# A change to a kernel

A Trainium2 kernel in raw Bass. Each change is traced through the code before it is run; then its result is given, and at the end why.

## The inputs

From the reference program:

~~~python
kernel_name = 'mk_vit_tower_d2_tok_img768_r4_1c9512'
~~~

The reference program's inputs, by name, type and shape:

~~~text
x: float32 [16, 3, 96, 96]
L0_tok_W_proj: float32 [192, 768]
L0_tok_b_proj: float32 [192]
L0_attn_gamma: float32 [192]
L0_attn_beta: float32 [192]
L0_attn_w_qkv: float32 [192, 2304]
L0_attn_w_out: float32 [768, 192]
L0_attn_b_out: float32 [192]
L0_ffn_w_in: float32 [1024, 192]
L0_ffn_g_in: float32 [192]
L0_ffn_w_out: float32 [192, 512]
L0_ffn_g_out: float32 [512]
L1_attn_qkv_weight: float32 [576, 192]
L1_attn_q_bias: float32 [192]
L1_attn_v_bias: float32 [192]
L1_attn_proj_weight: float32 [192, 192]
L1_attn_proj_bias: float32 [192]
L1_attn_ttt_lr_weight: float32 [12, 1, 192]
L1_attn_ttt_lr_bias: float32 [12, 1]
L1_attn_ttt_norm_weight: float32 [12, 16]
L1_attn_ttt_norm_bias: float32 [12, 16]
L1_attn_W1: float32 [12, 16, 16]
L1_attn_b1: float32 [12, 1, 16]
L1_ffn_gate_w: float32 [8, 192]
L1_ffn_w13: float32 [8, 1024, 192]
L1_ffn_w2: float32 [8, 192, 512]
L1_ffn_norm_w: float32 [8, 192]
~~~

## The kernel

This version passes the check below. Parts that the changes do not touch are left out, as marked.

~~~python
import math
from contextlib import ExitStack
import numpy as np
import concourse.bass as bass
from concourse import mybir
F32, F16, U32 = mybir.dt.float32, mybir.dt.float16, mybir.dt.uint32
ALU, ACT, AX = mybir.AluOpType, mybir.ActivationFunctionType, mybir.AxisListType
B, NP, D = 16, 36, 192
T = B * NP
CPP = 768
KC = CPP // 128
NT = -(-T // 128)
HF = D // 2
# ... lines 14 to 19 left out
TT = -(-B // G3)
# ... lines 21 to 30 stand in the diff
                  ("tg", D), ("tb", D), ("b1", D)]:
    ROWS[_name] = (_at, _n)
    _at += _n
NROW = _at
def rows_of(i):
    return min(128, T - 128 * i)
def tower(nc, d, out):
    ctx = ExitStack()
    with ctx:
        def sb(name, shape, dt=F32):
            return ctx.enter_context(nc.sbuf_tensor(name, shape, dt))
        def sem(name):
# ... lines 43 to 48 stand in the diff
        Vbd = arenaV[0:72, :].bitcast(F16).rearrange("p (b h y c x) -> p b h y c x", b=B, h=HP, y=2, x=2)
# ... lines 50 to 56 left out
        w13p, w2p = [], []
# ... lines 58 to 64 left out
        def carve(at, *dims, rows=128, dt=F32):
            n = int(np.prod(dims))
            w = n if dt == F32 else (n + 1) // 2
            assert at[0] + w <= A2W, (at, w)
            v = arena[0:rows, at[0]:at[0] + w]
            at[0] += w
            if dt != F32:
                v = v.bitcast(dt)
            if len(dims) == 2:
                v = v.rearrange("p (a b) -> p a b", a=dims[0])
            if len(dims) == 3:
                v = v.rearrange("p (a b c) -> p a b c", a=dims[0], b=dims[1])
            if len(dims) == 4:
                v = v.rearrange("p (a b c e) -> p a b c e", a=dims[0], b=dims[1], c=dims[2])
            return v
        at = [0]
# ... lines 81 to 89 left out
        at = [KC * T]
# ... lines 91 to 97 left out
        at = [0]
# ... lines 99 to 109 left out
        def weight_parts(n, rows=HF):
# ... lines 111 to 115 left out
        at = [0]
        xs = carve(at, NT, D)
        xsp = carve(at, 2, NT, D, dt=F16)
# ... lines 119 to 137 stand in the diff
        xc = sb("xc", [128, NT, D])
        xnT = sb("xnT", [HF, 2, TT * TR])
        xnp = xnT[:, :, :].rearrange("p j n -> p (j n)").bitcast(F16).rearrange("p (x j n) -> p x j n", x=2, j=2)
        rows = sb("rows", [128, NROW])
# ... lines 142 to 145 left out
        nw = sb("nw", [HF, 2, E])
        idf, idh = sb("idf", [128, 128]), sb("idh", [128, 128], F16)
# ... lines 148 to 153 stand in the diff
        bd = sb("bd", [HF + 1, HF])
        stage_a, stage2 = sb("stage_a", [128, 4 * FH]), sb("stage2", [128, 4, D])
# ... lines 156 to 178 left out
        cws, cwx = sb("cws", [SH, 2, 2]), sb("cwx", [SH, 2, 2, 2])
        warm = sb("warm", [128, 1])
        ones, nmagic = sb("ones", [128, 1]), sb("nmagic", [128, 1])
        kw = sb("kw", [128, NT])
        free = [sem(f"bank{i}_evacuated") for i in range(8)]
        full = [sem(f"bank{i}_filled") for i in range(8)]
        dve_s, act_s, pool_s = sem("dve_step"), sem("act_step"), sem("pool_step")
# ... lines 186 to 191 stand in the diff
        zeroed = sem("zeroed")
        v_stored, vbd_loaded = sem("v_stored"), [sem(f"v_of_pair{p}_loaded") for p in range(PAIRS)]
        exped, rinved, normed, hbias = sem("exped"), sem("rinved"), sem("normed"), sem("hbias")
        x_round, q_ready, yg_done, sq_done, arg2, pow2, y_round, yi_done = (sem(n) for n in (
# ... lines 196 to 203 stand in the diff
        xn_hi, xn_lo, q_hi, k_hi, v_hi, p_hi, p_lo, ao_hi = (sem(n) for n in (
            "xn_hi", "xn_lo", "q_hi", "k_hi", "v_hi", "p_hi", "p_lo", "ao_hi"))
        tt_sq, tt_var, tt_sqrt, tt_sig, tt_g = (sem(n) for n in (
# ... lines 207 to 216 stand in the diff
        def plan(*key, at=None):
            if at is None:
                at = ring[1][ring[0] % len(ring[1])]
                ring[0] += 1
            use[key] = (at, count[at])
            count[at] += 1
# ... lines 223 to 281 left out
        for i in range(NT):
            plan("proj", i)
        plan("logits")
# ... lines 285 to 304 stand in the diff
            b, n = use[key]
            if n:
                eng.wait_ge(free[b], n)
            return bank[b]
        def wait_full(eng, *key):
            b, n = use[key]
            eng.wait_ge(full[b], n + 1)
            return bank[b]
        def wait_evac(eng, *key):
            b, n = use[key]
            eng.wait_ge(free[b], n + 1)
        def fills(ins, *key):
            ins.then_inc(full[use[key][0]], 1)
        def frees(ins, *key):
            ins.then_inc(free[use[key][0]], 1)
        class Steps:
            def __init__(self, eng, s):
                self.eng, self.s, self.n = eng, s, 0
            def do(self, ins):
                ins.then_inc(self.s, 1)
                self.n += 1
            def settle(self):
                if self.n:
                    self.eng.wait_ge(self.s, self.n)
            def then(self, ins):
                self.do(ins)
                self.settle()
        def expert_high(pool, e):
            if e == 0:
# ... lines 334 to 349 stand in the diff
            def load(dst, name, src=None):
                sp.dma_start(dst, d[name] if src is None else src).then_inc(loaded(name), 16)
            for k in range(KC):
                sp.dma_start(xraw[:, k, :], d["xT"][:, k, :]).then_inc(loaded(f"x{k}"), 16)
                sp.dma_start(wpraw[:, k, :], d["wpT"][:, k, :]).then_inc(loaded(f"x{k}"), 16)
# ... lines 355 to 359 left out
                load(wqkvraw[:, :, o:o + AH * AD], name, d["wqkv"][:, :, o:o + AH * AD])
# ... lines 361 to 366 stand in the diff
            load(wa[:], "wa")
            load(wb[:, :, 2 * D:], "lrT")
            for i in range(NT):
                r = rows_of(i)
                wait_evac(sp, "v", i, 0)
                wait_evac(sp, "v", i, 1)
                sp.dma_start(v_scr[128 * i:128 * i + r, :], v_sb[0:r, i].rearrange("p h c x -> p (h c x)")).then_inc(v_stored, 16)
            sp.wait_ge(v_stored, 16 * NT)
            sp.wait_ge(zeroed, 2)
            src = v_scr.rearrange("(b k) (h y n) -> y k b h n", k=NP, h=HP, y=2)
            for b in range(B):
                for y_ in range(2):
                    sp.dma_start(Vbd[NP * y_:NP * y_ + NP, b, :, y_].rearrange("p h c x -> p h (c x)"),
# ... lines 380 to 385 stand in the diff
                sp.dma_start(out[128 * i:128 * i + r, :], h[0:r, i, :]).then_inc(stored, 16)
            sp.wait_ge(stored, 16 * NT)
        @block.tensor
        def _(pe):
            mm, tr = nc.tensor.matmul, nc.tensor.transpose
# ... lines 391 to 550 left out
            for jo in range(2):
                for n in range(2):
                    bk = claim(pe, "Q", jo, n)
                    for m, (a_, w_) in enumerate(PARTS):
                        for j in range(2):
                            ins = mm(bk[0:HF, 0:288], wa16[:, w_, j, HF * jo:HF * jo + HF], xnp[:, a_, j, 288 * n:288 * n + 288],
# ... lines 557 to 563 stand in the diff
                wait_evac(pe, "A", t)
# ... lines 565 to 623 left out
            pe.wait_ge(loaded("gateT"), 16)
# ... lines 625 to 628 left out
                    logits(i - 1)
# ... lines 630 to 650 stand in the diff
                        r = rows_of(i)
                        o = 128 * (i - 3 * c)
# ... lines 653 to 676 stand in the diff
                        for m in range(2):
                            f = o + 128 * (2 * rnd + m)
# ... lines 679 to 722 stand in the diff
            v = nc.vector
            def stats(i, A, c, second=None):
# ... lines 725 to 729 left out
                v.tensor_scalar(arg[0:r, i:i + 1], mv[0:r, i, 1:2], A, c, ALU.mult, ALU.add).then_inc(ln_arg, 1)
# ... lines 731 to 1074 left out
                st_.do(v.max_index(topi[:, i, :], top[:, i, :], lg[:, i, :]))
# ... lines 1076 to 1082 stand in the diff
            st_.settle()
            st_.do(v.tensor_tensor(mk[:], m1[:], m2[:], ALU.add))
            v.tensor_tensor(mk16[:], m1[:], m2[:], ALU.add).then_inc(mk_done, 1)
            for i in range(NT):
                r = rows_of(i)
                dve.wait_ge(xs_hi, i + 1)
                ins = v.tensor_tensor(xsp[0:r, 1, i, :], xs[0:r, i, :], xsp[0:r, 0, i, :], ALU.subtract)
# ... lines 1090 to 1105 stand in the diff
            st_.settle()
# ... lines 1107 to 1180 stand in the diff
                bk = wait_full(dve, "acc", i // 2)
                v.tensor_tensor(h[0:r, i, :], bk[0:r, D * (i % 2):D * (i % 2) + D], h[0:r, i, :], ALU.add).then_inc(fin, 1)
        @block.scalar
        def _(act):
# ... lines 1185 to 1189 left out
            for k in range(KC):
                act.wait_ge(loaded(f"x{k}"), 32)
# ... lines 1192 to 1315 left out
            def k_masked(t):
                bk = wait_full(act, "A", t)
                for b in range(G3):
                    ins = a(Km[:, G3 * t + b, :, 0:HF], bk[0:TR, 0:D].rearrange("p (j n) -> p j n", j=2), ACT.Copy,
                            scale=bmask[:, b:b + 1])
# ... lines 1321 to 1333 left out
            def roots(k):
# ... lines 1335 to 1337 left out
                else:
# ... lines 1339 to 1345 stand in the diff
            rates(0)
# ... lines 1347 to 1358 left out
            rates(1)
# ... lines 1360 to 1373 stand in the diff
                if i == 0:
# ... lines 1375 to 1377 left out
            for i in range(NT):
                r = rows_of(i)
                act.wait_ge(xs_f, i + 1)
                a(xsp[0:r, 0, i, :], xs[0:r, i, :], ACT.Copy).then_inc(xs_hi, 1)
# ... lines 1382 to 1420 stand in the diff
            st_.do(g.memset(nmagic[:], -MAGIC))
# ... lines 1422 to 1466 left out
            g.memset(xnp[:, :, :, T:], 0.0).then_inc(zeroed, 1)
            pool.wait_ge(ln_x, 2 * NT)
            for i in range(NT):
                r = rows_of(i)
                ins = g.tensor_tensor(h[0:r, i, :], h[0:r, i, :], row("pb", r), ALU.add)
                if i < NT - 1:
# ... lines 1473 to 1487 stand in the diff
                both = [x[0:r, :].rearrange("p (x n) -> p x n", x=2)[:, :, i] for x in (rs, arg, half_)]
                g.tensor_tensor(both[0], both[1], both[2], ALU.pow).then_inc(ln_pow, 1)
                if i == 1:
                    wait_full(pool, "proj", NT - 1)
# ... lines 1492 to 1501 stand in the diff
        return c(a.reshape(a.shape[0] // p, p, *a.shape[1:]).swapaxes(0, 1))
    patches = x["x"].reshape(B, 3, 6, 16, 6, 16).transpose(1, 3, 5, 0, 2, 4).reshape(CPP, T)
    rows = [x["L1_attn_v_bias"], x["L0_tok_b_proj"], x["L1_attn_ttt_lr_bias"].reshape(-1), x["L0_attn_b_out"], x["L0_ffn_g_in"],
# ... lines 1505 to 1509 left out
    return {
# ... lines 1511 to 1526 left out
        "nw": tiles(x["L1_ffn_norm_w"].T, HF),
        "w13": c(x["L1_ffn_w13"].transpose(2, 0, 1).reshape(2, HF, E, 2 * FH).transpose(1, 2, 0, 3)),
        "w2": c(x["L1_ffn_w2"].transpose(2, 0, 1).reshape(4, 128, E, D).transpose(1, 2, 0, 3)),
        "idf": np.eye(128, dtype=np.float32),
# ... lines 1531 to 1536 stand in the diff
        "hsel": c((np.arange(D)[:, None] // TD == np.arange(TH)).astype(np.float32).reshape(2, HF, TH).swapaxes(0, 1)),
# ... lines 1538 to 1551 left out
~~~

## The check

Each version is built for the chip and then run in the instruction-level simulator with its race detector on. The run must end, and the outputs must be finite and agree with the reference within bounds. A version can fail by a data race, a semaphore race, a deadlock, NaN or inf, wrong values, a read of memory that it has not written, or a refusal by the build. The simulator fills memory that was never written with NaN and refuses most reads of bytes that still belong to an earlier tile.

## Change 1, to the kernel above

~~~diff
--- before.py
+++ after.py
@@ -21,10 +21,13 @@
 TR = G3 * NP
 E, CAP = 8, int(math.ceil(1.25 * 2 * T / 8))
 SH = CAP // 2
+LATE = (E - 2, E - 1)
+SLOTS = (E - len(LATE)) * CAP
 KCOLS = ((0, T // 2), (T // 2, T))
 QCOLS = ((0, T // 2 + 64 - NP), (T // 2 + 64 - NP, T))
 PARTS = ((0, 0), (0, 1), (1, 0))
 MAGIC = 12582912.0
+TABLES = ("tri", "iota", "iota8", "slot", "rowbase", "spare", "early", "tid", "bmask", "hsel", "bd")
 ROWS = {}
 _at = 0
 for _name, _n in [("vb", D), ("b_proj", D), ("lrb", TH), ("b_out", D), ("g_in", D), ("g_out", FH), ("pb", D),
@@ -43,6 +46,8 @@
             return ctx.enter_context(nc.semaphore(name))
         bank = [ctx.enter_context(nc.psum_tensor(f"bank{i}", [128, 512], F32)) for i in range(8)]
         v_scr = nc.dram_tensor("v_scratch", (T, AH * 2 * AD), F16).ap()
+        x_scr = nc.dram_tensor("x_scratch", (T + 1, D), F32).ap()
+        y_scr = nc.dram_tensor("y_scratch", (SLOTS + 128, D), F32).ap()
         V_W, K_W, WQKV_W = B * HP * 128, HP * B * 72, 2 * 3 * AH * AD
         arenaV = sb("arena_v", [128, V_W])
         arenaK = sb("arena_k", [128, K_W + WQKV_W])
@@ -119,19 +124,28 @@
         oh = carve(at, 2, NT, CAP, dt=F16)
         ohT = carve(at, 2, 2, T, rows=SH, dt=F16)
         posb = carve(at, T, rows=SH, dt=F16)
-        zf = carve(at, 2, CAP, rows=HF)
-        zp = carve(at, 2, 2, CAP, rows=HF, dt=F16)
+        zp2 = [carve(at, 2, 2, CAP, rows=HF, dt=F16) for _ in range(2)]
         sgm = carve(at, 2, 2 * CAP)
         actf = carve(at, 4, CAP)
-        actp = carve(at, 2, 4, CAP, dt=F16)
-        yp = carve(at, 2, 2, D, rows=SH, dt=F16)
+        actp2 = [carve(at, 2, 4, CAP, dt=F16) for _ in range(2)]
+        yp2 = [carve(at, 2, 2, D, rows=SH, dt=F16) for _ in range(2)]
         yf = carve(at, 2, D, rows=SH)
+        ys = carve(at, 2, 2 * D, rows=SH)
+        zr = carve(at, E - 1, 2 * D, rows=SH)
+        gat = arenaV[:, 0:2 * NT * D].rearrange("p (x i d) -> p x i d", x=2, i=NT)
         lg = carve(at, NT, E)
         top, topf = carve(at, NT, 8), carve(at, NT, 8)
         topi = carve(at, NT, 8).bitcast(U32)
-        m1, m2, mk = carve(at, NT, E), carve(at, NT, E), carve(at, NT, E)
+        mm2, mt2, mk = carve(at, 2, NT, E), carve(at, 2, NT, E), carve(at, NT, E)
+        m1, m2 = mm2[:, 0], mm2[:, 1]
+        wm1, wm2 = carve(at, NT, E), carve(at, NT, E)
         mk16, pos16 = carve(at, NT, E, dt=F16), carve(at, NT, E, dt=F16)
         posf, cw, kp = carve(at, NT, E), carve(at, NT, E), carve(at, NT, E)
+        row_at, fits = carve(at, NT, E), carve(at, NT, E)
+        dsum = carve(at, 2, NT)
+        get_at = carve(at, 2, NT).bitcast(U32)
+        ohc, tok16 = carve(at, 2, NT, CAP, dt=F16), carve(at, 2, NT, E, dt=F16)
+        tok_at = carve(at, 2, E, rows=SH).bitcast(U32)
         cwp = carve(at, NT, E, 2, dt=F16)
         wts = carve(at, NT, 4)
         h = sb("h", [128, NT, D])
@@ -148,6 +162,9 @@
         tri, ones16 = sb("tri", [128, 128], F16), sb("ones16", [128, 128], F16)
         iota = sb("iota", [128, CAP], F16)
         iota8 = sb("iota8", [128, E])
+        rowbase, early = sb("rowbase", [128, E]), sb("early", [128, E])
+        spare, tid = sb("spare", [128, 1]), sb("tid", [128, NT])
+        zero = sb("zero", [128, D])
         slot = sb("slot", [SH, 2])
         bmask = sb("bmask", [TR, G3])
         hsel = sb("hsel", [HF, 2, TH])
@@ -186,6 +203,7 @@
         ln_arg, ln_pow, ln_x = sem("ln_arg"), sem("ln_pow"), sem("ln_x")
         ld = {}
         def loaded(name):
+            name = "tables" if name in TABLES else name
             if name not in ld:
                 ld[name] = sem(f"loaded_{name}")
             return ld[name]
@@ -196,8 +214,7 @@
             "xi_rounded", "xi_quantised", "y_times_g", "ysq_done", "y_arg", "y_pow", "y_rounded", "yi_quantised"))
         wq_part, wq_sum, wq_done = sem("weight_sums"), sem("weights_rounded"), sem("weights_quantised")
         bdw1_done = sem("bdw1_done")
-        ehi_loaded = [sem(f"expert{e}_hi_loaded") for e in range(E)]
-        elo_loaded = [sem(f"expert{e}_lo_loaded") for e in range(E)]
+        expert_loaded = [sem(f"expert{e}_loaded") for e in range(E)]
         negated = sem("expert_hi_negated")
         x_hi, x_lo, wv_hi, wv_lo, wqk_hi, wqk_lo, wo_hi, wo_lo = (sem(n) for n in (
             "patch_hi", "patch_lo", "wv_hi", "wv_lo", "wqk_hi", "wqk_lo", "wo_hi", "wo_lo"))
@@ -207,10 +224,14 @@
             "ttt_square", "ttt_var", "ttt_sqrt", "ttt_sigmoid", "ttt_grad"))
         tw_hi, tw_lo, x1_hi = (sem(n) for n in ("ttt_weight_hi", "ttt_weight_lo", "ttt_x_hi"))
         z_squared, e_done, o_done = (sem(n) for n in ("ttt_z_squared", "ttt_rstd_spread", "ttt_out"))
-        mk_done, pos_done, lam, ex1, cw_done, xs_f, xs_hi, xs_done = (sem(n) for n in (
-            "mask_done", "pos_done", "logit_gap", "gap_exp", "cw_done", "xs_scaled", "xs_hi", "xs_lo"))
-        oh_done, oht_done, z_done, acth, act_done, yp_done, moe_combined = (sem(n) for n in (
-            "onehot", "onehotT", "z_split", "act_hi", "act_lo", "y_split", "moe_combined"))
+        mk_done, lam, ex1, cw_done, xs_f, xs_hi, xs_done = (sem(n) for n in (
+            "mask_done", "logit_gap", "gap_exp", "cw_done", "xs_scaled", "xs_hi", "xs_lo"))
+        oh_done, oht_done, z_hi, act_hi, act_lo, yp_done = (sem(n) for n in (
+            "onehot", "onehotT", "z_hi", "act_hi", "act_lo", "y_split"))
+        cleared, placed, x_stored, gathered, picked, tok_done, get_done = (sem(n) for n in (
+            "scratch_cleared", "zero_made", "x_rows_stored", "rows_gathered", "choices_onehot", "tokens_marked", "get_index"))
+        zr_loaded = [sem(f"rows_of_expert{e}_loaded") for e in range(E)]
+        y_stored = [sem(f"y_of_expert{e}_stored") for e in range(E)]
         fin, stored = sem("output_ready"), sem("output_stored")
         use, count = {}, [0] * 8
         ring = [0, list(range(8))]
@@ -285,20 +306,26 @@
         for i in range(NT):
             plan("x2T", i)
         plan("pos")
-        ring = [0, [3, 4, 5, 6, 7]]
-        for b in range(3):
-            plan("acc", b, at=b)
+        ring = [0, list(range(8))]
+        plan("z", 0)
+        plan("tok")
         for s in range(E + 1):
-            if s < E:
-                plan("posb", s, 0)
-                plan("posb", s, 1)
-                plan("z", s)
-            if s >= 1:
-                plan("y", s - 1)
             if s < E:
                 for r in range(2):
                     plan("g", s, r)
                     plan("u", s, r)
+            if s == 0:
+                plan("y", 0)
+            if s + 1 < E:
+                plan("z", s + 1)
+                if s + 1 in LATE:
+                    plan("posb", s + 1, 0)
+                    plan("posb", s + 1, 1)
+            if s >= 2:
+                plan("y", s - 1)
+        others = [b for b in range(8) if b != use[("y", E - 1)][0]]
+        for b in range(3):
+            plan("acc", b, at=others[b])
         def at_bank(*key):
             return bank[use[key][0]]
         def claim(eng, *key):
@@ -334,16 +361,16 @@
                 wait_full(pool, "PV", PAIRS - 1)
             if e == E - 1:
                 wait_full(pool, "proj", NT - 1)
-            nc.gpsimd.dma_start(w13p[e][:, 0], d["w13"][:, e]).then_inc(ehi_loaded[e], 16)
-            nc.gpsimd.dma_start(w2p[e][:, 0], d["w2"][:, e]).then_inc(ehi_loaded[e], 16)
+            nc.gpsimd.dma_start(w13p[e][:, 0], d["w13"][:, e]).then_inc(expert_loaded[e], 16)
+            nc.gpsimd.dma_start(w2p[e][:, 0], d["w2"][:, e]).then_inc(expert_loaded[e], 16)
         def negate_high(act, e):
-            act.wait_ge(ehi_loaded[e], 32)
+            act.wait_ge(expert_loaded[e], 32)
             nc.scalar.activation(w13p[e][:, 1], w13p[e][:, 0], ACT.Copy, scale=-1.0).then_inc(negated, 1)
             nc.scalar.activation(w2p[e][:, 1], w2p[e][:, 0], ACT.Copy, scale=-1.0).then_inc(negated, 1)
         def expert_low(pool, e):
             pool.wait_ge(negated, 2 * e + 2)
-            nc.gpsimd.dma_start(w13p[e][:, 1], d["w13"][:, e], accum_op=ALU.add).then_inc(elo_loaded[e], 16)
-            nc.gpsimd.dma_start(w2p[e][:, 1], d["w2"][:, e], accum_op=ALU.add).then_inc(elo_loaded[e], 16)
+            nc.gpsimd.dma_start(w13p[e][:, 1], d["w13"][:, e], accum_op=ALU.add).then_inc(expert_loaded[e], 16)
+            nc.gpsimd.dma_start(w2p[e][:, 1], d["w2"][:, e], accum_op=ALU.add).then_inc(expert_loaded[e], 16)
         block = ctx.enter_context(nc.Block())
         @block.sync
         def _(sp):
@@ -361,6 +388,7 @@
             load(stage13, "w_in")
             load(stage2[:], "w_out2")
             for name, t in [("tri", tri), ("iota", iota), ("iota8", iota8), ("slot", slot),
+                            ("rowbase", rowbase), ("spare", spare), ("early", early), ("tid", tid),
                             ("bmask", bmask), ("hsel", hsel), ("bd", bd), ("nw", nw), ("wvT", wb[:, :, D:2 * D]),
                             ("wkn", wkn), ("w1s", w1s), ("wpj", wpj), ("gateT", gateT)]:
                 load(t if name == "wvT" else t[:], name)
@@ -380,6 +408,18 @@
                                  src[y_, :, b]).then_inc(vbd_loaded[b // 2], 16)
             wait_full(sp, "q", HP - 1, 1)
             load(woraw, "woT")
+            sp.wait_ge(placed, 1)
+            sp.dma_start(x_scr[T:, :], zero[0:1, :]).then_inc(cleared, 16)
+            sp.dma_start(y_scr[SLOTS:, :], zero[:, :]).then_inc(cleared, 16)
+            for i in range(NT):
+                r = rows_of(i)
+                sp.wait_ge(xs_f, i + 1)
+                sp.dma_start(x_scr[128 * i:128 * i + r, :], xs[0:r, i, :]).then_inc(x_stored, 16)
+            for e in range(E):
+                if e not in LATE:
+                    wait_evac(sp, "y", e)
+                    sp.dma_start(y_scr[CAP * e:CAP * e + CAP, :].rearrange("(k p) d -> p k d", k=2),
+                                 ys[:, e % 2].rearrange("p (k d) -> p k d", k=2)).then_inc(y_stored[e], 16)
             for i in range(NT):
                 r = rows_of(i)
                 sp.wait_ge(fin, i + 1)
@@ -557,7 +597,7 @@
                                      start=m + j == 0, stop=m == 2 and j == 1)
                     fills(ins, "Q", jo, n)
             ttt_linear(1)
-            pe.wait_ge(loaded("hsel"), 16)
+            pe.wait_ge(loaded("tables"), 16 * len(TABLES))
             pe.wait_ge(zeroed, 4)
             def weight_gradient(t):
                 pe.wait_ge(tt_g, t // 3 + 1)
@@ -630,21 +670,55 @@
             logits(NT - 1)
             bk = claim(pe, "pos")
             pe.wait_ge(mk_done, 1)
-            pe.wait_ge(loaded("tri"), 16)
+            pe.wait_ge(loaded("tables"), 16 * len(TABLES))
             for i in range(NT):
                 r = rows_of(i)
                 for k in range(i + 1):
                     ins = mm(bk[0:r, E * i:E * i + E], (tri if k == i else ones16)[0:rows_of(k), 0:r],
                              mk16[0:rows_of(k), k, :], start=k == 0, stop=k == i)
             fills(ins, "pos")
-            for b in range(3):
-                bk = claim(pe, "acc", b)
-                r, n = (128, 2 * D) if b < 2 else (T - 512, D)
-                mm(bk[0:r, 0:n], tri[:, 0:1].broadcast_to([128, r]), tri[:, 0:1].broadcast_to([128, n]), start=True, stop=False)
-            pe.wait_ge(xs_done, 1)
-            pe.wait_ge(cw_done, 1)
-            pe.wait_ge(pos_done, 1)
-            def dispatch(e):
+            def rows_transposed(e):
+                pe.wait_ge(zr_loaded[e], 32)
+                bk = claim(pe, "z", e)
+                for j in range(2):
+                    for k in range(2):
+                        ins = tr(bk[0:HF, CAP * j + SH * k:CAP * j + SH * k + SH],
+                                 zr[:, e - 1, D * k + HF * j:D * k + HF * j + HF], idf[0:SH, 0:SH])
+                if e not in LATE:
+                    fills(ins, "z", e)
+            def rows_selected(e):
+                pe.wait_ge(xs_done, 1)
+                pe.wait_ge(oh_done, 1)
+                bk = claim(pe, "z", e)
+                for j in range(2):
+                    for i in range(NT):
+                        r = rows_of(i)
+                        for x in range(2):
+                            ins = mm(bk[0:HF, CAP * j:CAP * j + CAP], xsp[0:r, x, i, HF * j:HF * j + HF],
+                                     oh[0:r, 0, i, :], start=i == 0 and x == 0, stop=i == NT - 1 and x == 1)
+                fills(ins, "z", e)
+            def tokens_of_slots():
+                pe.wait_ge(picked, 1)
+                pe.wait_ge(tok_done, 1)
+                bk = claim(pe, "tok")
+                for s in range(2):
+                    for x in range(2):
+                        for i in range(NT):
+                            r = rows_of(i)
+                            ins = mm(bk[0:SH, E * s:E * s + E], ohc[0:r, x, i, SH * s:SH * s + SH], tok16[0:r, x, i, :],
+                                     start=x == 0 and i == 0, stop=x == 1 and i == NT - 1)
+                fills(ins, "tok")
+            def slot_weights(e):
+                n = LATE.index(e)
+                pe.wait_ge(oh_done, 2 + n)
+                pe.wait_ge(cw_done, 1)
+                bk = at_bank("z", e)
+                for s in range(2):
+                    for i in range(NT):
+                        r = rows_of(i)
+                        ins = mm(bk[0:SH, 2 * CAP + 2 * s:2 * CAP + 2 * s + 2], oh[0:r, 1 - n, i, SH * s:SH * s + SH],
+                                 cwp[0:r, i, e, :], start=i == 0, stop=i == NT - 1)
+                fills(ins, "z", e)
                 for c in range(2):
                     bk = claim(pe, "posb", e, c)
                     for i in ((0, 1, 2), (3, 4))[c]:
@@ -653,24 +727,9 @@
                         ins = mm(bk[0:SH, o:o + r], pos16[0:r, i, e:e + 1].broadcast_to([r, SH]), idh[0:r, 0:r],
                                  start=True, stop=True)
                     fills(ins, "posb", e, c)
-                bk = claim(pe, "z", e)
-                pe.wait_ge(oh_done, e + 1)
-                for j in range(2):
-                    for i in range(NT):
-                        r = rows_of(i)
-                        for x in range(2):
-                            ins = mm(bk[0:HF, CAP * j:CAP * j + CAP], xsp[0:r, x, i, HF * j:HF * j + HF],
-                                     oh[0:r, e % 2, i, :], start=i == 0 and x == 0, stop=i == NT - 1 and x == 1)
-                for s in range(2):
-                    for i in range(NT):
-                        r = rows_of(i)
-                        ins = mm(bk[0:SH, 2 * CAP + 2 * s:2 * CAP + 2 * s + 2], oh[0:r, e % 2, i, SH * s:SH * s + SH],
-                                 cwp[0:r, i, e, :], start=i == 0, stop=i == NT - 1)
-                fills(ins, "z", e)
             def up_gate(e):
-                pe.wait_ge(z_done, e + 1)
-                pe.wait_ge(ehi_loaded[e], 32)
-                pe.wait_ge(elo_loaded[e], 32)
+                wait_evac(pe, "z", e)
+                pe.wait_ge(expert_loaded[e], 64)
                 for rnd in range(2):
                     for key, o in (("g", 0), ("u", FH)):
                         bk = claim(pe, key, e, rnd)
@@ -679,44 +738,52 @@
                             n = 0
                             for wx, zx in ((0, 0), (0, 1), (1, 0)):
                                 for j in range(2):
-                                    ins = mm(bk[:, CAP * m:CAP * m + CAP], w13p[e][:, wx, j, f:f + 128], zp[:, zx, j, :],
+                                    ins = mm(bk[:, CAP * m:CAP * m + CAP], w13p[e][:, wx, j, f:f + 128], zp2[e % 2][:, zx, j, :],
                                              start=n == 0, stop=n == 5)
                                     n += 1
                         fills(ins, key, e, rnd)
             def down(e):
-                pe.wait_ge(act_done, e + 1)
+                pe.wait_ge(act_lo, e + 1)
                 bk = claim(pe, "y", e)
                 for s in range(2):
                     n = 0
                     for m in range(4):
                         for wx, ax in ((0, 0), (0, 1), (1, 0)):
-                            ins = mm(bk[0:SH, D * s:D * s + D], actp[:, ax, m, SH * s:SH * s + SH], w2p[e][:, wx, m, :],
+                            ins = mm(bk[0:SH, D * s:D * s + D], actp2[e % 2][:, ax, m, SH * s:SH * s + SH], w2p[e][:, wx, m, :],
                                      start=n == 0, stop=n == 11)
                             n += 1
                 fills(ins, "y", e)
             def combine(e):
-                pe.wait_ge(yp_done, e + 1)
-                pe.wait_ge(oht_done, e + 1)
+                pe.wait_ge(yp_done, LATE.index(e) + 1)
+                pe.wait_ge(oht_done, LATE.index(e) + 1)
                 for i in range(NT):
                     r = rows_of(i)
                     for s in range(2):
                         for x in range(2):
-                            ins = mm(bank[i // 2][0:r, D * (i % 2):D * (i % 2) + D], ohT[:, e % 2, s, 128 * i:128 * i + r],
-                                     yp[:, x, s, :], start=False,
+                            ins = mm(at_bank("acc", i // 2)[0:r, D * (i % 2):D * (i % 2) + D], ohT[:, LATE.index(e), s, 128 * i:128 * i + r],
+                                     yp2[LATE.index(e)][:, x, s, :], start=False,
                                      stop=e == E - 1 and s == 1 and x == 1 and (i % 2 == 1 or i == NT - 1))
                     if e == E - 1 and (i % 2 == 1 or i == NT - 1):
                         fills(ins, "acc", i // 2)
-                if e < E - 1:
-                    ins.then_inc(moe_combined, 1)
+            rows_selected(0)
+            tokens_of_slots()
             for s in range(E + 1):
                 if s < E:
-                    dispatch(s)
-                if s >= 1:
+                    up_gate(s)
+                if s == 0:
+                    down(0)
+                if s + 1 < E:
+                    rows_transposed(s + 1)
+                    if s + 1 in LATE:
+                        slot_weights(s + 1)
+                if s >= 2:
                     down(s - 1)
-                if s < E:
-                    up_gate(s)
-                if s >= 1:
-                    combine(s - 1)
+            for b in range(3):
+                bk = claim(pe, "acc", b)
+                r, n = (128, 2 * D) if b < 2 else (T - 512, D)
+                mm(bk[0:r, 0:n], tri[:, 0:1].broadcast_to([128, r]), tri[:, 0:1].broadcast_to([128, n]), start=True, stop=False)
+            for e in LATE:
+                combine(e)
         @block.vector
         def _(dve):
             st_ = Steps(dve, dve_s)
@@ -1076,7 +1143,7 @@
             v.tensor_tensor(wts[:, :, 0], top[:, :, 1], top[:, :, 0], ALU.subtract).then_inc(lam, 1)
             st_.settle()
             st_.then(v.tensor_copy(topf[:], topi[:]))
-            dve.wait_ge(loaded("iota8"), 16)
+            dve.wait_ge(loaded("tables"), 16 * len(TABLES))
             i8 = iota8[:, :].unsqueeze(1).broadcast_to([128, NT, E])
             st_.do(v.tensor_tensor(m1[:], i8, topf[:, :, 0:1].broadcast_to([128, NT, E]), ALU.is_equal))
             st_.do(v.tensor_tensor(m2[:], i8, topf[:, :, 1:2].broadcast_to([128, NT, E]), ALU.is_equal))
@@ -1090,16 +1157,6 @@
                 if i < NT - 1:
                     st_.do(ins)
             ins.then_inc(xs_done, 1)
-            dve.wait_ge(ex1, 1)
-            st_.then(v.tensor_scalar(wts[:, :, 2], wts[:, :, 1], 1.0, None, ALU.add))
-            st_.then(v.reciprocal(wts[:, :, 2], wts[:, :, 2]))
-            st_.then(v.tensor_tensor(wts[:, :, 3], wts[:, :, 1], wts[:, :, 2], ALU.mult))
-            st_.do(v.tensor_tensor(m1[:], m1[:], wts[:, :, 2:3].broadcast_to([128, NT, E]), ALU.mult))
-            st_.do(v.tensor_tensor(m2[:], m2[:], wts[:, :, 3:4].broadcast_to([128, NT, E]), ALU.mult))
-            st_.settle()
-            st_.then(v.tensor_tensor(cw[:], m1[:], m2[:], ALU.add))
-            st_.then(v.tensor_copy(cwp[:, :, :, 0], cw[:]))
-            v.tensor_tensor(cwp[:, :, :, 1], cw[:], cwp[:, :, :, 0], ALU.subtract).then_inc(cw_done, 1)
             bk = wait_full(dve, "pos")
             st_.do(v.tensor_scalar(posf[:, 0:NT - 1, :], bk[:, 0:E * (NT - 1)].rearrange("p (i e) -> p i e", e=E), 1.0, None, ALU.add))
             frees(v.tensor_scalar(posf[0:64, NT - 1, :], bk[0:64, E * (NT - 1):E * NT], 1.0, None, ALU.add), "pos")
@@ -1107,74 +1164,139 @@
             wait_evac(dve, "pos")
             st_.then(v.tensor_tensor(posf[:], posf[:], mk[:], ALU.mult))
             st_.do(v.tensor_scalar(kp[:], posf[:], float(CAP), None, ALU.is_le))
-            st_.do(v.tensor_scalar(posf[:], posf[:], -1.0, None, ALU.add))
-            st_.settle()
-            st_.do(v.tensor_tensor(kp[:], kp[:], cw[:], ALU.mult))
-            v.tensor_copy(pos16[:], posf[:]).then_inc(pos_done, 1)
-            st_.settle()
-            st_.then(v.tensor_reduce(kw[:], kp[:], AX.X, ALU.add))
-            dve.wait_ge(loaded("iota"), 16)
-            dve.wait_ge(loaded("slot"), 16)
-            def onehots(e):
-                if e >= 2:
-                    wait_full(dve, "z", e - 2)
+            st_.then(v.tensor_scalar(posf[:], posf[:], -1.0, None, ALU.add))
+            dve.wait_ge(loaded("tables"), 16 * len(TABLES))
+            def onehots(e, b):
                 for i in range(NT):
                     r = rows_of(i)
-                    ins = v.tensor_scalar(oh[0:r, e % 2, i, :], iota[0:r, :], posf[0:r, i, e:e + 1], None, ALU.is_equal)
+                    ins = v.tensor_scalar(oh[0:r, b, i, :], iota[0:r, :], posf[0:r, i, e:e + 1], None, ALU.is_equal)
                     if i < NT - 1:
                         st_.do(ins)
                 ins.then_inc(oh_done, 1)
             def onehots_t(e):
                 wait_evac(dve, "posb", e, 0)
                 wait_evac(dve, "posb", e, 1)
-                if e >= 2:
-                    dve.wait_ge(moe_combined, e - 1)
-                st_.do(v.tensor_scalar(ohT[:, e % 2, 0, :], posb[:, :], slot[:, 0:1], None, ALU.is_equal))
-                v.tensor_scalar(ohT[:, e % 2, 1, :], posb[:, :], slot[:, 1:2], None, ALU.is_equal).then_inc(oht_done, 1)
-            def z_split(e):
-                wait_evac(dve, "z", e)
-                if e >= 1:
-                    wait_full(dve, "u", e - 1, 1)
-                st_.then(v.tensor_copy(zp[:, 0], zf[:, :, :]))
-                v.tensor_tensor(zp[:, 1], zf[:, :, :], zp[:, 0], ALU.subtract).then_inc(z_done, 1)
-                st_.then(v.tensor_tensor(cws[:, e % 2, :], cwx[:, e % 2, :, 0], cwx[:, e % 2, :, 1], ALU.add))
-            onehots(0)
+                n = LATE.index(e)
+                st_.do(v.tensor_scalar(ohT[:, n, 0, :], posb[:, :], slot[:, 0:1], None, ALU.is_equal))
+                v.tensor_scalar(ohT[:, n, 1, :], posb[:, :], slot[:, 1:2], None, ALU.is_equal).then_inc(oht_done, 1)
+            def z_low(e):
+                bk = wait_full(dve, "z", e)
+                dve.wait_ge(z_hi, e + 1)
+                if e in LATE:
+                    n = LATE.index(e)
+                    st_.do(v.tensor_tensor(cws[:, n, :], cwx[:, n, :, 0], cwx[:, n, :, 1], ALU.add))
+                for j in range(2):
+                    ins = v.scalar_tensor_tensor(out=zp2[e % 2][:, 1, j, :], in0=bk[0:HF, CAP * j:CAP * j + CAP], scalar=nw[:, j, e:e + 1],
+                                                 in1=zp2[e % 2][:, 0, j, :], op0=ALU.mult, op1=ALU.subtract)
+                    if j == 0:
+                        st_.do(ins)
+                frees(ins, "z", e)
+            def activated(e):
+                for rnd in range(2):
+                    bk = wait_full(dve, "u", e, rnd)
+                    wait_evac(dve, "g", e, rnd)
+                    if e >= 1 and rnd == 0:
+                        dve.wait_ge(act_hi, e)
+                        dve.wait_ge(act_lo, e)
+                    frees(v.tensor_tensor(actf[:, 2 * rnd:2 * rnd + 2, :], bk[:, 0:2 * CAP].rearrange("p (m n) -> p m n", m=2),
+                                          sgm[:, rnd, :].rearrange("p (m n) -> p m n", m=2), ALU.mult), "u", e, rnd)
+            def activated_low(e):
+                wait_evac(dve, "u", e, 0)
+                wait_evac(dve, "u", e, 1)
+                dve.wait_ge(act_hi, e + 1)
+                v.tensor_tensor(actp2[e % 2][:, 1], actf[:, :, :], actp2[e % 2][:, 0], ALU.subtract).then_inc(act_lo, 1)
+            def routing_weights():
+                dve.wait_ge(ex1, 1)
+                st_.then(v.tensor_scalar(wts[:, :, 2], wts[:, :, 1], 1.0, None, ALU.add))
+                st_.then(v.reciprocal(wts[:, :, 2], wts[:, :, 2]))
+                st_.then(v.tensor_tensor(wts[:, :, 3], wts[:, :, 1], wts[:, :, 2], ALU.mult))
+                st_.do(v.tensor_tensor(wm1[:], m1[:], wts[:, :, 2:3].broadcast_to([128, NT, E]), ALU.mult))
+                st_.do(v.tensor_tensor(wm2[:], m2[:], wts[:, :, 3:4].broadcast_to([128, NT, E]), ALU.mult))
+                st_.settle()
+                st_.then(v.tensor_tensor(cw[:], wm1[:], wm2[:], ALU.add))
+                st_.do(v.tensor_copy(cwp[:, :, :, 0], cw[:]))
+                st_.do(v.tensor_tensor(kp[:], kp[:], cw[:], ALU.mult))
+                st_.do(v.tensor_copy(pos16[:], posf[:]))
+                st_.settle()
+                v.tensor_tensor(cwp[:, :, :, 1], cw[:], cwp[:, :, :, 0], ALU.subtract).then_inc(cw_done, 1)
+                st_.then(v.tensor_reduce(kw[:], kp[:], AX.X, ALU.add))
+            def choices():
+                v.tensor_tensor(tok16[:], mm2[:], tid[:, :].unsqueeze(1).unsqueeze(3).broadcast_to([128, 2, NT, E]),
+                                ALU.mult).then_inc(tok_done, 1)
+                st_.then(v.tensor_tensor(mt2[:], mm2[:], posf[:].unsqueeze(1).broadcast_to([128, 2, NT, E]), ALU.mult))
+                st_.then(v.tensor_reduce(dsum[:], mt2[:], AX.X, ALU.add))
+                for x in range(2):
+                    for i in range(NT):
+                        r = rows_of(i)
+                        ins = v.tensor_scalar(ohc[0:r, x, i, :], iota[0:r, :], dsum[0:r, x, i:i + 1], None, ALU.is_equal)
+                        if x == 0 or i < NT - 1:
+                            st_.do(ins)
+                ins.then_inc(picked, 1)
+            def token_index():
+                bk = wait_full(dve, "tok")
+                frees(v.tensor_scalar(tok_at[:], bk[0:SH, 0:2 * E].rearrange("p (s e) -> p s e", s=2), float(T), None, ALU.add), "tok")
+            def get_index():
+                st_.do(v.tensor_scalar(fits[:], posf[:], float(CAP), None, ALU.is_lt))
+                st_.then(v.tensor_tensor(row_at[:], posf[:], rowbase[:, :].unsqueeze(1).broadcast_to([128, NT, E]), ALU.add))
+                st_.then(v.tensor_tensor(row_at[:], row_at[:], fits[:], ALU.mult))
+                st_.then(v.tensor_tensor(row_at[:], row_at[:], early[:, :].unsqueeze(1).broadcast_to([128, NT, E]), ALU.mult))
+                st_.then(v.tensor_tensor(mt2[:], mm2[:], row_at[:].unsqueeze(1).broadcast_to([128, 2, NT, E]), ALU.mult))
+                st_.then(v.tensor_reduce(dsum[:], mt2[:], AX.X, ALU.add))
+                v.tensor_scalar(get_at[:], dsum[:], spare[:, 0:1], None, ALU.add).then_inc(get_done, 1)
+            def y_weighed(e):
+                n = LATE.index(e)
+                bk = wait_full(dve, "y", e)
+                if n:
+                    dve.wait_ge(yp_done, n)
+                for k in range(2):
+                    ins = v.tensor_scalar(yf[:, k, :], bk[0:SH, D * k:D * k + D], cws[:, n, k:k + 1], None, ALU.mult)
+                    if k == 0:
+                        st_.do(ins)
+                frees(ins, "y", e)
+                wait_evac(dve, "y", e)
+                st_.then(v.tensor_copy(yp2[n][:, 0], yf[:, :, :]))
+                v.tensor_tensor(yp2[n][:, 1], yf[:, :, :], yp2[n][:, 0], ALU.subtract).then_inc(yp_done, 1)
+            def add_rows(x):
+                for i in range(NT):
+                    r = rows_of(i)
+                    st_.do(v.scalar_tensor_tensor(out=h[0:r, i, :], in0=gat[0:r, x, i, :], scalar=wts[0:r, i, 2 + x:3 + x],
+                                                  in1=h[0:r, i, :], op0=ALU.mult, op1=ALU.add))
+                st_.settle()
+            onehots(0, 0)
+            choices()
+            z_low(0)
+            token_index()
             for s in range(E + 1):
+                if s < E:
+                    activated(s)
+                if s == 0:
+                    activated_low(0)
+                    routing_weights()
+                if s + 1 < E:
+                    z_low(s + 1)
+                if 1 <= s < E:
+                    activated_low(s)
+                if s == 1:
+                    get_index()
                 if s == 2:
                     for i in range(NT):
                         r = rows_of(i)
                         st_.do(v.scalar_tensor_tensor(out=h[0:r, i, :], in0=xc[0:r, i, :], scalar=kw[0:r, i:i + 1],
                                                       in1=h[0:r, i, :], op0=ALU.mult, op1=ALU.add))
-                if s < E:
-                    z_split(s)
-                if s >= 1:
-                    e = s - 1
-                    bk = wait_full(dve, "y", e)
-                    if e >= 1:
-                        dve.wait_ge(moe_combined, e)
-                    for k in range(2):
-                        ins = v.tensor_scalar(yf[:, k, :], bk[0:SH, D * k:D * k + D], cws[:, e % 2, k:k + 1], None, ALU.mult)
-                        if k == 0:
-                            st_.do(ins)
-                    frees(ins, "y", e)
-                    wait_evac(dve, "y", e)
-                    st_.then(v.tensor_copy(yp[:, 0], yf[:, :, :]))
-                    v.tensor_tensor(yp[:, 1], yf[:, :, :], yp[:, 0], ALU.subtract).then_inc(yp_done, 1)
-                if s < E:
-                    onehots_t(s)
-                    if s + 1 < E:
-                        onehots(s + 1)
-                    for rnd in range(2):
-                        bk = wait_full(dve, "u", s, rnd)
-                        wait_evac(dve, "g", s, rnd)
-                        if s >= 1 and rnd == 0:
-                            dve.wait_ge(acth, s)
-                            dve.wait_ge(act_done, s)
-                        frees(v.tensor_tensor(actf[:, 2 * rnd:2 * rnd + 2, :], bk[:, 0:2 * CAP].rearrange("p (m n) -> p m n", m=2),
-                                              sgm[:, rnd, :].rearrange("p (m n) -> p m n", m=2), ALU.mult), "u", s, rnd)
-                    wait_evac(dve, "u", s, 1)
-                    dve.wait_ge(acth, s + 1)
-                    v.tensor_tensor(actp[:, 1], actf[:, :, :], actp[:, 0], ALU.subtract).then_inc(act_done, 1)
+                    st_.settle()
+                if s == 3:
+                    onehots(LATE[0], 1)
+                if s == 4:
+                    wait_full(dve, "z", 0)
+                    onehots(LATE[1], 0)
+                if s + 1 in LATE:
+                    onehots_t(s + 1)
+                if s - 1 == LATE[0]:
+                    y_weighed(s - 1)
+            y_weighed(LATE[1])
+            dve.wait_ge(gathered, 16 * 2 * NT)
+            add_rows(0)
+            add_rows(1)
             st_.settle()
             for i in range(NT):
                 r = rows_of(i)
@@ -1339,7 +1461,7 @@
                     wait_evac(act, "var", n)
                 a(hv[1][:, n * 36:n * 36 + 36], hv[0][:, n * 36:n * 36 + 36], ACT.Sqrt).then_inc(tt_sqrt, 1)
             table(ACT.Sqrt)
-            act.wait_ge(loaded("bmask"), 16)
+            act.wait_ge(loaded("tables"), 16 * len(TABLES))
             z_square(0)
             k_masked(0)
             roots(0)
@@ -1360,14 +1482,15 @@
             table(ACT.Sqrt)
             for u in range(3):
                 z_out(u)
+            negate_high(act, 1)
             roots(2)
-            negate_high(act, 1)
             for u in range(3, TT):
                 z_out(u)
             roots(3)
             table(ACT.Exp)
             negate_high(act, 2)
             negate_high(act, 3)
+            negate_high(act, 4)
             for i in range(NT):
                 r = rows_of(i)
                 bk = wait_full(act, "x2T", i)
@@ -1382,39 +1505,60 @@
             act.wait_ge(lam, 1)
             a(wts[:, :, 1], wts[:, :, 0], ACT.Exp).then_inc(ex1, 1)
             table(ACT.Silu)
-            negate_high(act, 4)
+            def z_high(e):
+                bk = wait_full(act, "z", e)
+                if e >= 2:
+                    wait_full(act, "u", e - 2, 1)
+                if e in LATE:
+                    st_.do(a(cwx[:, LATE.index(e)], bk[0:SH, 2 * CAP:2 * CAP + 4].rearrange("p (s x) -> p s x", s=2), ACT.Copy))
+                st_.do(a(zp2[e % 2][:, 0, 0, :], bk[0:HF, 0:CAP], ACT.Copy, scale=nw[:, 0, e:e + 1]))
+                a(zp2[e % 2][:, 0, 1, :], bk[0:HF, CAP:2 * CAP], ACT.Copy, scale=nw[:, 1, e:e + 1]).then_inc(z_hi, 1)
+            def positions(e):
+                if e == LATE[1]:
+                    act.wait_ge(oht_done, 1)
+                for c in range(2):
+                    bk = wait_full(act, "posb", e, c)
+                    n = (384, T - 384)[c]
+                    frees(a(posb[:, 384 * c:384 * c + n], bk[0:SH, 0:n], ACT.Copy), "posb", e, c)
+            def gates(e):
+                for rnd in range(2):
+                    bk = wait_full(act, "g", e, rnd)
+                    if e >= 1:
+                        wait_evac(act, "u", e - 1, rnd)
+                    frees(a(sgm[:, rnd, :], bk[:, 0:2 * CAP], ACT.Silu), "g", e, rnd)
+            def activated_high(e):
+                wait_evac(act, "u", e, 0)
+                wait_evac(act, "u", e, 1)
+                if e >= 2:
+                    wait_full(act, "y", e - 2)
+                a(actp2[e % 2][:, 0], actf[:, :, :], ACT.Copy).then_inc(act_hi, 1)
+            def y_copied(e):
+                bk = wait_full(act, "y", e)
+                if e >= 2:
+                    act.wait_ge(y_stored[e - 2], 16)
+                frees(a(ys[:, e % 2], bk[0:SH, 0:2 * D], ACT.Copy), "y", e)
+            z_high(0)
             for s in range(E):
+                gates(s)
+                if s == 0:
+                    activated_high(0)
+                    y_copied(0)
+                if s + 1 < E:
+                    z_high(s + 1)
+                    if s + 1 in LATE:
+                        positions(s + 1)
                 if s >= 1:
-                    act.wait_ge(oht_done, s)
-                for c in range(2):
-                    bk = wait_full(act, "posb", s, c)
-                    n = (384, T - 384)[c]
-                    frees(a(posb[:, 384 * c:384 * c + n], bk[0:SH, 0:n], ACT.Copy), "posb", s, c)
-                bk = wait_full(act, "z", s)
-                if s >= 1:
-                    act.wait_ge(z_done, s)
-                if s >= 2:
-                    act.wait_ge(yp_done, s - 1)
-                for j in range(2):
-                    st_.do(a(zf[:, j, :], bk[0:HF, CAP * j:CAP * j + CAP], ACT.Copy, scale=nw[:, j, s:s + 1]))
-                frees(a(cwx[:, s % 2], bk[0:SH, 2 * CAP:2 * CAP + 4].rearrange("p (s x) -> p s x", s=2), ACT.Copy), "z", s)
-                if s in (1, 3, 5):
-                    negate_high(act, 5 + s // 2)
-                for rnd in range(2):
-                    bk = wait_full(act, "g", s, rnd)
-                    if s >= 1:
-                        wait_evac(act, "u", s - 1, rnd)
-                    frees(a(sgm[:, rnd, :], bk[:, 0:2 * CAP], ACT.Silu), "g", s, rnd)
-                wait_evac(act, "u", s, 0)
-                wait_evac(act, "u", s, 1)
-                if s >= 1:
-                    wait_full(act, "y", s - 1)
-                a(actp[:, 0], actf[:, :, :], ACT.Copy).then_inc(acth, 1)
+                    activated_high(s)
+                if s >= 2 and s - 1 not in LATE:
+                    y_copied(s - 1)
+                if s < 3:
+                    negate_high(act, 5 + s)
         @block.gpsimd
         def _(pool):
             st_ = Steps(pool, pool_s)
             g = nc.gpsimd
             g.memset(half_[:], -0.5).then_inc(pool_s, 1)
+            g.memset(zero[:], 0.0).then_inc(placed, 1)
             st_.n += 1
             st_.do(g.memset(ones16[:], 1.0))
             st_.do(g.memset(ones[:], 1.0))
@@ -1473,15 +1617,13 @@
                     st_.do(ins)
             ins.then_inc(hbias, 1)
             wait_full(pool, "down", NT - 1)
-            pool.wait_ge(loaded("bmask"), 16)
+            pool.wait_ge(loaded("tables"), 16 * len(TABLES))
             for t in range(TT):
                 st_.do(g.tensor_copy(Km[:, G3 * t:G3 * t + G3, :, HF], bmask[:, :].unsqueeze(2).broadcast_to([TR, G3, 2])))
             st_.do(g.memset(q32[0:HF, :, T:], 0.0))
             st_.settle()
             g.memset(q32[HF:HF + 1, :, :], 1.0).then_inc(zeroed, 1)
             expert_low(pool, 1)
-            expert_low(pool, 2)
-            expert_low(pool, 3)
             for i in range(NT):
                 r = rows_of(i)
                 pool.wait_ge(ln_arg, 3 * NT + i + 1)
@@ -1492,10 +1634,26 @@
                     st_.then(g.memset(lg[:], 0.0))
                     g.memset(posf[:], 0.0).then_inc(zeroed, 1)
             expert_high(pool, E - 1)
-            expert_low(pool, 4)
-            expert_low(pool, 5)
-            expert_low(pool, 6)
-            expert_low(pool, 7)
+            expert_low(pool, 2)
+            expert_low(pool, 3)
+            pool.wait_ge(cleared, 32)
+            pool.wait_ge(x_stored, 16 * NT)
+            wait_evac(pool, "tok")
+            for e in range(1, E):
+                for k in range(2):
+                    nc.gpsimd.indirect_dma_start(zr[:, e - 1, D * k:D * k + D], None, x_scr[:, :],
+                                                 bass.IndirectOffsetOnAxis(ap=tok_at[:, k, e:e + 1], axis=0)).then_inc(zr_loaded[e], 16)
+                if 3 <= e < E - 1:
+                    expert_low(pool, e + 1)
+            pool.wait_ge(get_done, 1)
+            for e in range(E):
+                if e not in LATE:
+                    pool.wait_ge(y_stored[e], 16)
+            for x in range(2):
+                for i in range(NT):
+                    r = rows_of(i)
+                    nc.gpsimd.indirect_dma_start(gat[0:r, x, i, :], None, y_scr[:, :],
+                                                 bass.IndirectOffsetOnAxis(ap=get_at[0:r, x, i:i + 1], axis=0)).then_inc(gathered, 16)
 def laid_out(x):
     c = np.ascontiguousarray
     def tiles(a, p):
@@ -1531,6 +1689,10 @@
         "idh": np.eye(128, dtype=np.float16),
         "tri": np.triu(np.ones((128, 128)), 1).astype(np.float16),
         "iota": c(np.broadcast_to(np.arange(CAP), (128, CAP)).astype(np.float16)),
+        "rowbase": (CAP * np.arange(E)[None, :] - SLOTS - np.arange(128)[:, None]).astype(np.float32),
+        "spare": (SLOTS + np.arange(128)[:, None]).astype(np.float32),
+        "tid": (128 * np.arange(NT)[None, :] + np.arange(128)[:, None] - T).astype(np.float32),
+        "early": c(np.broadcast_to(~np.isin(np.arange(E), LATE), (128, E)).astype(np.float32)),
         "iota8": c(np.broadcast_to(np.arange(E), (128, E)).astype(np.float32)),
         "slot": np.arange(CAP).reshape(2, SH).T.astype(np.float32).copy(),
         "bmask": (img[:, None] == np.arange(G3)).astype(np.float32),
~~~

### Trace

1. Hunks in order.
- Constants LATE=(6,7), SLOTS=1080 and TABLES (11 names).
- DRAM x_scr [577,192] and y_scr [1208,192].
- Arena carves: zp2, actp2, yp2, ys, zr and others; gat laid over arenaV.
- Tables rowbase, early, spare, tid; tile zero.
- loaded() maps table names to one semaphore; expert hi and lo semaphores merge; new semaphores.
- New bank plan.
- SP loads, clears and stores; PE schedule; DVE routing and loop; ACT loop; Pool gathers; host tables.

2. Sizes: T=576, CAP=ceil(180)=180, SH=90, NT=5. Carve up to lg: 960+960+900+1152+288+720+720+720+1440+768+384+768+2688=12468 words; the rest adds about 1.7k. A2W is in left-out lines, so the total cannot be formed.

3. `name = "tables" if name in TABLES else name`. Do the increments equal the waits? The load list holds tri, iota, iota8, slot, rowbase, spare, early, tid, bmask, hsel and bd: 11 loads, 176. Every printed wait asks `16 * len(TABLES)`=176, met only when all have landed. No wait for bd is printed; its reader is in left-out lines and cannot be judged. A wait left at 16 there would be met by any table, so this stays an open risk.

4. `expert_loaded[e]`: can low-half increments meet the 32 of negate_high? expert_low waits `negated >= 2e+2`, and ACT negates 0..4, then 5, 6, 7 at s=0, 1, 2, in order. So low DMAs start only after the wait for 32 passed. up_gate needs 64, which takes all four.

5. Bank plan. z0:0, tok:1, g/u of 0: 2 to 5, y0:6, z1:7. s=1: 0 to 3, z2:4. s=2: g5 u6 g7 u0, z3:1, y1:2. s=5: g7 u0 g1 u2, z6:3, posb 4 and 5, y4:6. s=7: g7 u0 g1 u2, y6:3; then y7:4. PE claims in that order: up_gate, down(0) at s=0, rows_transposed, slot_weights, down(s-1). `others` leaves out bank 4, so acc takes 0, 1, 2, last used by u, g, u of expert 7. Each use but acc has one free: z and u by DVE, g and posb by ACT, tok by DVE, y by ACT for early and DVE for late.

6. Deadlock at s=0: PE down(0) waits act_lo 1; DVE activated_low(0) waits act_hi 1; ACT activated_high(0) waits both u frees, which DVE gives before. z1 needs zr_loaded[1]; Pool waits cleared 32, x_stored 80 and tok evacuated, and token_index precedes the DVE loop. No cycle.

7. Middle: Pool at e=4 runs expert_low(5), waiting negated 12, given by ACT at the end of s=0. That needs z1, gathered earlier. At e=5 the need is negate 6, end of s=1, with z2; at e=6 negate 7, end of s=2, with y1 and z3. All those gathers were issued before. y1 comes from down(1) at PE s=2, needing act_lo 2 from DVE s=1. It closes.

8. End: slot_weights(6) waits oh_done 2 (DVE s=3) and reads oh 1; slot_weights(7) waits 3 (s=4) and reads oh 0. positions(7) waits oht_done 1, given at s=5. y_weighed(6) waits y6, from PE s=7 after up_gate(7). down(7) waits act_lo 8 and y_weighed(7) follows. combine waits yp_done 1 then 2. The chain ends.

9. PSUM: do ACT and DVE read one z bank together? z_low does `dve.wait_ge(z_hi, e + 1)`, and z_hi sits on the last ACT read. slot_weights writes the late z bank before its fill, so no reader is there yet. Its start clears bits over the bank but, as the Trainium skill states on PSUM, not data, so the finished transposes stay. z_low has one PSUM tensor input, as VectorE requires.

10. Buffer reuse. zp2[e%2]: z_high waits u(e-2,1) full, so up_gate(e-2) has read it. actp2: waits y(e-2) full. actf: DVE waits act_hi and act_lo of e-1. sgm: waits u(e-1) evacuated. ys: y_copied waits y_stored[e-2]. yf: y_weighed(7) waits yp_done 1. ohT and yp2 have one buffer per late expert.

11. Indices. tid=token-576 and tok_at=sum+576: an empty slot reads row 576, the zero row; token 0 gives 0. fp16 holds these integers exactly. For an early fitting choice, (pos+180e-1080-p)+(1080+p)=180e+pos; otherwise 1080+p, zeroed. Both are in bounds. The store `(k p) d -> p k d` puts slot 90k+p at ys[p,k], matching down's halves.

12. Who writes the gathered bytes? x_scr is filled by five stores plus row T; y_scr by six experts plus 128 zero rows. Pool waits x_stored, cleared and every early y_stored. The Trainium skill says only the full increment shows that DMA data landed; each store has a wait for its full count, and shared counters are waited at their totals (32, 80, 160).

13. gat in arenaV: only expert weights could lie there after PV, and their placement is in left-out lines. y_stored 0..5 orders it behind experts 0 to 5; no printed line shows 6 or 7 there.

14. Values: early rows get wts 2+x in add_rows; late choices fetch zero and arrive through combine with cws. kp is taken before the -1 and kw after cw; each DVE result is settled before DVE reads it, add_rows included.

15. Nothing printed fails. The riskiest new access is the y_scr gather, closed by `pool.wait_ge(y_stored[e], 16)` with `cleared`. The remaining doubt is an unprinted bd wait on the merged table semaphore, along with the arena sizes. The forecast is a pass with moderate confidence.

Verdict before the run: it passes the check (chance of passing: 60 in 100).

### Result

The version passed the check. It also gave the right result on a Trainium2 chip.

## Why change 1 passed

A near version failed with a data race:

~~~text
RaceCondition: Single-core race (core 0)
WRITE(z_scratch) without proper synchronization with prior op WRITE(z_scratch) that updates rows_scattered to 80, but this WRITE only waited on rows_scattered >= 0. Both are SDMA packets (numbered per (queue, engine) ring, over the whole run, in the order their producers registered them): prior is packet #28 on SWDGE queue 0 (qPoolDynamic) engine 0; current is packet #33 on SWDGE queue 0 (qPoolDynamic) engine 0: same ring (engine 0), but no packet from #28 up to (not including) #33 carries DMB or WB, and a bit on the later packet itself orders nothing before it. Remedy: DMB or WB on the earlie [cut]
[cut]
~~~

From that version to this one (the hunks that bear on the fault; 12 others are left out):

~~~diff
--- before.py
+++ after.py
@@ -47,6 +47,6 @@
         bank = [ctx.enter_context(nc.psum_tensor(f"bank{i}", [128, 512], F32)) for i in range(8)]
         v_scr = nc.dram_tensor("v_scratch", (T, AH * 2 * AD), F16).ap()
-        z_scr = nc.dram_tensor("z_scratch", (SLOTS + T, D), F32).ap()
-        y_scr = nc.dram_tensor("y_scratch", (SLOTS + T, D), F32).ap()
+        x_scr = nc.dram_tensor("x_scratch", (T + 1, D), F32).ap()
+        y_scr = nc.dram_tensor("y_scratch", (SLOTS + 128, D), F32).ap()
         V_W, K_W, WQKV_W = B * HP * 128, HP * B * 72, 2 * 3 * AH * AD
         arenaV = sb("arena_v", [128, V_W])
@@ -406,12 +410,10 @@
             load(woraw, "woT")
             sp.wait_ge(placed, 1)
-            sp.dma_start(z_scr[0:SLOTS, :].rearrange("(p k) d -> p k d", p=120),
-                         zero[0:120, :].unsqueeze(1).broadcast_to([120, SLOTS // 120, D])).then_inc(cleared, 16)
-            sp.dma_start(y_scr[SLOTS:, :].rearrange("(p k) d -> p k d", p=96),
-                         zero[0:96, :].unsqueeze(1).broadcast_to([96, T // 96, D])).then_inc(cleared, 16)
-            sp.wait_ge(scattered, 16 * 2 * NT)
-            for e in range(1, E):
-                sp.dma_start(zr[:, e - 1].rearrange("p (k d) -> p k d", k=2),
-                             z_scr[CAP * e:CAP * e + CAP, :].rearrange("(k p) d -> p k d", k=2)).then_inc(zr_loaded[e], 16)
+            sp.dma_start(x_scr[T:, :], zero[0:1, :]).then_inc(cleared, 16)
+            sp.dma_start(y_scr[SLOTS:, :], zero[:, :]).then_inc(cleared, 16)
+            for i in range(NT):
+                r = rows_of(i)
+                sp.wait_ge(xs_f, i + 1)
+                sp.dma_start(x_scr[128 * i:128 * i + r, :], xs[0:r, i, :]).then_inc(x_stored, 16)
             for e in range(E):
                 if e not in LATE:
@@ -1153,14 +1167,4 @@
             st_.then(v.tensor_scalar(posf[:], posf[:], -1.0, None, ALU.add))
             dve.wait_ge(loaded("tables"), 16 * len(TABLES))
-            def row_index(out):
-                st_.then(v.tensor_tensor(mt2[:], mm2[:], row_at[:].unsqueeze(1).broadcast_to([128, 2, NT, E]), ALU.mult))
-                st_.then(v.tensor_reduce(dsum[:], mt2[:], AX.X, ALU.add))
-                return v.tensor_tensor(out, dsum[:], spare[:, :].unsqueeze(1).broadcast_to([128, 2, NT]), ALU.add)
-            st_.do(v.tensor_scalar(fits[:], posf[:], float(CAP), None, ALU.is_lt))
-            st_.then(v.tensor_tensor(row_at[:], posf[:], rowbase[:], ALU.add))
-            st_.then(v.tensor_tensor(row_at[:], row_at[:], fits[:], ALU.mult))
-            row_index(put_at[:]).then_inc(put_done, 1)
-            dve.wait_ge(loaded("tables"), 16 * len(TABLES))
-            dve.wait_ge(loaded("tables"), 16 * len(TABLES))
             def onehots(e, b):
                 for i in range(NT):
@@ -1613,13 +1638,12 @@
             expert_low(pool, 3)
             pool.wait_ge(cleared, 32)
-            pool.wait_ge(put_done, 1)
-            pool.wait_ge(xs_f, NT)
-            for x in range(2):
-                for i in range(NT):
-                    r = rows_of(i)
-                    nc.gpsimd.indirect_dma_start(z_scr[:, :], bass.IndirectOffsetOnAxis(ap=put_at[0:r, x, i:i + 1], axis=0),
-                                                 xs[0:r, i, :], None).then_inc(scattered, 16)
-            for e in range(4, E):
-                expert_low(pool, e)
+            pool.wait_ge(x_stored, 16 * NT)
+            wait_evac(pool, "tok")
+            for e in range(1, E):
+                for k in range(2):
+                    nc.gpsimd.indirect_dma_start(zr[:, e - 1, D * k:D * k + D], None, x_scr[:, :],
+                                                 bass.IndirectOffsetOnAxis(ap=tok_at[:, k, e:e + 1], axis=0)).then_inc(zr_loaded[e], 16)
+                if 3 <= e < E - 1:
+                    expert_low(pool, e + 1)
             pool.wait_ge(get_done, 1)
             for e in range(E):
@@ -1666,7 +1690,7 @@
         "tri": np.triu(np.ones((128, 128)), 1).astype(np.float16),
         "iota": c(np.broadcast_to(np.arange(CAP), (128, CAP)).astype(np.float16)),
-        "rowbase": c((CAP * np.arange(E)[None, None, :] - SLOTS - 128 * np.arange(NT)[None, :, None]
-                      - np.arange(128)[:, None, None]).astype(np.float32)),
-        "spare": c((SLOTS + 128 * np.arange(NT)[None, :] + np.arange(128)[:, None]).astype(np.float32)),
+        "rowbase": (CAP * np.arange(E)[None, :] - SLOTS - np.arange(128)[:, None]).astype(np.float32),
+        "spare": (SLOTS + np.arange(128)[:, None]).astype(np.float32),
+        "tid": (128 * np.arange(NT)[None, :] + np.arange(128)[:, None] - T).astype(np.float32),
         "early": c(np.broadcast_to(~np.isin(np.arange(E), LATE), (128, E)).astype(np.float32)),
         "iota8": c(np.broadcast_to(np.arange(E), (128, E)).astype(np.float32)),
~~~

The easiest break was the scratch DRAM that routes rows to experts. In the near version Pool issued ten `indirect_dma_start` writes into `z_scr`, all counted on `rows_scattered`, with no wait between them. The message reports WRITE against WRITE on `z_scratch`: the prior raises `rows_scattered` to 80, which is the fifth scatter (x=0, i=4), and the later one "only waited on rows_scattered >= 0". Likely it is an x=1 scatter; the message does not name it. The old index sent a choice that did not fit to `SLOTS` plus its token number, the same row for x=0 and x=1, so two scatters could share a spare row.

The rule comes from the message (same ring, no DMB or WB) and agrees with the Trainium skill on DMA: two DMA writes of the same bytes are not ordered by sharing an engine; a wait on the first one's completion semaphore orders them.

Here no indirect DMA writes DRAM. SP writes `x_scr[128 * i:128 * i + r, :]`, disjoint rows, plus row T. Pool waits `cleared` 32, `x_stored` 80 and the `tok` evacuation, then only reads `x_scr` into a separate `zr` piece per expert and half, which PE reads after `zr_loaded[e]` reaches 32. `y_scr` is likewise written in disjoint blocks and read after `y_stored[e]`.

The trace in hindsight. The deciding steps are 11 and 12: indices in bounds, and every store waited at its full count before the gathers. Step 12 lists the writers of `x_scr` but never states that their rows are disjoint, the very point on which the near version failed; step 15 names the later `y_scr` gather as riskiest instead. Step 2 (A2W), step 3 (the reader of `bd`), step 4 (the first negation, expert 0) and step 13 (what else lies in `arenaV`) rested on left-out lines. The pass settles those doubts for the simulated run: the arena fitted, and no race on `bd` or `gat` was reported. The chip run gave the right result.

To carry over. When rows move through DRAM scratch by index, check whether two indirect writes without a wait between them can name the same row, spare rows included; for the scratch rows, static disjoint stores followed by indirect reads need only the wait for the stores' full counts, and the index tile needs its own wait, as with the `tok` evacuation here.
